# A change to a kernel

A Trainium2 kernel in raw Bass for eight cores. Each change is traced through the code before it is run; then its result is given, and at the end why.

## The inputs

From the reference program:

~~~python
kernel_name = 'mk_conv_preact_d1_conv_nchw192_9b1ea6'
_drawn_inputs = setup_inputs
def setup_inputs(seed: int = 0):
    np.random.seed(seed)
    _w = jnp.asarray
    def _rec_inputs():
        import jax
        import jax.numpy as jnp
        _gk = jax.random.key(seed)
        x = -0.0002221 + 1 * jax.random.normal(jax.random.fold_in(_gk, 1), (2, 192, 256, 256), jnp.float32)
        return x
    x = _rec_inputs()
    def _L0_conv_setup():
        import jax, jax.numpy as jnp
        import numpy as np
        DIM = 192
        HEADS = 8
        EPS = 1e-12
        def _l2norm(t):
            n = jnp.sqrt(jnp.sum(t * t, axis=-1, keepdims=True))
            return t / jnp.maximum(n, EPS)
        key = jax.random.key(seed)
        k1, k2, k3, k4 = jax.random.split(key, 4)
        b, c, h, w = (2, DIM, 256, 256)
        x = jax.random.normal(k1, (b, c, h, w), dtype=jnp.float32)
        qkv_w = jax.random.normal(k2, (3 * c, c), dtype=jnp.float32) * (1.0 / np.sqrt(c))
        dw_w = jax.random.normal(k3, (3 * c, 1, 3, 3), dtype=jnp.float32) * (1.0 / 3.0)
        proj_w = jax.random.normal(k4, (c, c), dtype=jnp.float32) * (1.0 / np.sqrt(c))
        temperature = jnp.ones((HEADS, 1, 1), dtype=jnp.float32)
        return {'x': x, 'qkv_w': qkv_w, 'dw_w': dw_w, 'proj_w': proj_w, 'temperature': temperature}
    _L0_conv_all = _L0_conv_setup()
    _L0_conv_in = {k: v for k, v in _L0_conv_all.items() if k in ('qkv_w', 'dw_w', 'proj_w', 'temperature', )}
    del _L0_conv_all
    return {
        "x": x,
        "L0_conv_qkv_w": _L0_conv_in["qkv_w"],
        "L0_conv_dw_w": _L0_conv_in["dw_w"],
        "L0_conv_proj_w": _L0_conv_in["proj_w"],
        "L0_conv_temperature": _L0_conv_in["temperature"],
    }
def setup_inputs(seed=0):
    import zlib
    import numpy as np
    out = dict(_drawn_inputs(seed))
    spreads = {'L0_conv_temperature': (1.0, 0.2)}
    factors = {}
    for name, (base, spread) in spreads.items():
        noise = np.random.default_rng([zlib.crc32(name.encode()), seed]).standard_normal(out[name].shape)
        drawn = base * np.exp(spread * noise) if base else spread * noise
        out[name] = jnp.asarray(drawn.astype(out[name].dtype))
    for name, factor in factors.items():
        out[name] = (out[name] * factor).astype(out[name].dtype)
    return out
~~~

## The kernel

This version passes the check below. Parts that the changes do not touch are left out, as marked.

~~~python
from contextlib import ExitStack
import numpy as np
from concourse import mybir
ALU = mybir.AluOpType
ACT = mybir.ActivationFunctionType
F32 = mybir.dt.float32
AX_X = mybir.AxisListType.X
CORES = 8
P = 128
BATCH, C, H, W = 2, 192, 256, 256
HEADS, HC = 8, 24
CHUNKS = 8
ROWS1 = H // CHUNKS
ROW_GROUPS, CHUNK_GROUPS = 2, 2
ROWS2 = ROWS1 // ROW_GROUPS
OWN = CHUNKS // CHUNK_GROUPS
REST = C - P
SETS1, SETS2 = ROWS1 + 2, ROWS2 + 2
PAD = W + 2
LQ, LK = HC * OWN, HC * CHUNKS
GROUP = 32
MAIN_HEADS = P // GROUP
EXTRA = GROUP - HC
OUT_COLS = W + W // 2
LATE_HEADS = [6, 7, 4, 5]
HALF_HEADS = {"rest": [6, 7, 6, 7], "extra": [4, 5, 4, 5]}
GROUPS = 32
GN_EPS, NORM_EPS = 1e-5, 1e-12
BN = 512
GN_ROWS = 16
GN_CHUNK = GN_ROWS * W
GN_PER_PARTITION = C * H // P
GN_PARTS = [(r, GN_ROWS) for r in range(0, GN_PER_PARTITION, GN_ROWS)][:-1] + [
    (GN_PER_PARTITION - 16, 8), (GN_PER_PARTITION - 8, 4), (GN_PER_PARTITION - 4, 4)]
X_SLOTS = CHUNKS + CHUNKS // 2
GN_RING = 4
BANK = 512
DMA = 16
TAPS = [(dy, dx) for dy in range(3) for dx in range(3)]
LAST = len(TAPS) - 1
CHUNK_HALVES, ROW_PAIRS = "own chunks, others", "even rows, odd rows"
TILES = {"k0": (8, C, None), "q0": (4, 0, None), "k_rest": (4, C + P, CHUNK_HALVES), "q_rest": (4, P, ROW_PAIRS),
         "v0": (8, 2 * C, None), "v_rest": (4, 2 * C + P, CHUNK_HALVES)}
NAMES = list(TILES)
SLOTS = {name: n for name, (n, _, _) in TILES.items()}
STAGE1, STAGE2 = NAMES[:4], NAMES[4:]
FIRST_SLOT = {name: sum(SLOTS[m] for m in NAMES[:i]) for i, name in enumerate(NAMES)}
ALL_SLOTS = sum(SLOTS.values())
QK_SLOTS = sum(SLOTS[m] for m in STAGE1)
USED_BY = {"k0": "v0", "q0": "v_rest"}
RING_OF = {v: k for k, v in USED_BY.items()} | {m: m for m in STAGE1}
DVE_TILES = ["k0", "q0", "k_rest"]
PRODUCTS = {m: 2 for m in DVE_TILES + STAGE2}
def products(m, r):
    return 0 if m in DVE_TILES and r == 0 else PRODUCTS[m]
def tap_count(m, r, k):
    return sum(len(TAPS) - products(m, n) for n in range(r)) + k - products(m, r) + 1
def made(m, r, n):
    return sum(products(m, i) for i in range(r)) + n + 1
def added(m, r, n):
    return sum(products(m, i) - 1 for i in range(r) if products(m, i)) + n
U_RING = {"k0": 4, "q0": 4, "k_rest": 4, "q_rest": 2}
def u_schedule():
    def fills(g):
        tiles = STAGE2 if g >= SETS1 else ["q_rest"] + DVE_TILES if g % 2 else DVE_TILES
        return [(g, m, j) for m in tiles for j in range(SLOTS[m] // 2)]
    first1 = fills(0) + fills(1) + fills(2)
    steps1 = [fills(r + 3) for r in range(ROWS1)]
    steps1[-1] += fills(SETS1 + 1) + fills(SETS1 + 2)
    steps2 = [fills(SETS1 + r + 3) if r + 3 < SETS2 else [] for r in range(ROWS2 + 1)]
    return first1, steps1, steps2
def fill_groups(r, fills):
    if r + 1 == ROWS1:
        return [[], [], [], fills[:2], fills[2:]]
    return [fills[2 * n:2 * n + 2] for n in range(4)] + [fills[8:]]
def small_fill_schedule():
    order = []
# ... lines 78 to 84 left out
                order += [("row_pair", r, 0)]
            if r == 2:
                order += [("bias", 0, 0)]
    return order
def late_schedule():
    order = [("attn", 0, j) for j in range(4)]
    for n in range(ROWS2):
        order += [(what, n, j) for what in ("attended", "projected") for j in range(4)]
    return order
CAUGHT_UP = 12
LATE_BANKS = 6
def attended_in(r):
    if r < 2:
        return []
    return [r - 2] if r < CAUGHT_UP else [r - 2, r - 1] if r == CAUGHT_UP else [r - 1]
def parted(r, fills):
    return [fills] if r == 2 else [fills[n:n + 2] for n in range(0, len(fills), 2)]
def conv_preact_core(nc, x_img, x_k, x_v, x_own, w_qkv_t, taps_in, proj_in, temperature, ident_in, group_avg_in, group_sel_in,
                     edge_mask_in, out):
    first_fills1, step_fills1, step_fills2 = u_schedule()
    u_order = first_fills1 + sum(step_fills1, []) + sum(step_fills2, [])
    u_index = {f: n for n, f in enumerate(u_order)}
    small_index = {f: n for n, f in enumerate(small_fill_schedule())}
    late_index = {f: n for n, f in enumerate(late_schedule())}
    def u_count(g, tile):
        return u_index[g, tile, SLOTS[tile] // 2 - 1] + 1
    def set_count(g):
        return max(n for f, n in u_index.items() if f[0] == g or f[:2] == (g + 1, "q_rest")) + 1
    def first_set(tile):
        return 0 if tile in STAGE1 else SETS1
    k_norms = nc.dram_tensor("k_norms", [C, CHUNKS], F32).ap()
    q_norms = nc.dram_tensor("q_norms", [C, OWN], F32).ap()
    with ExitStack() as ctx:
        nc.disable_value_cache = True
        ctx.enter_context(nc.allow_non_contiguous_dma("norms of a few KB are permuted"))
        def sb(name, shape, dt=F32):
            return ctx.enter_context(nc.sbuf_tensor(name, shape, dt))
        def sem(name):
            return ctx.enter_context(nc.semaphore(name))
        w_main, w_rest = sb("w_main", [P, 3 * C]), sb("w_rest", [P, 3 * C])
        taps = sb("taps", [P, len(TILES), 9])
# ... lines 126 to 148 left out
        result = sb("result", [P, 2, OWN, OUT_COLS])
        product_mem = sb("product_mem", [P, 16, W])
        u_start = {m: PAD * sum(U_RING[n] * SLOTS[n] for n in STAGE1[:i]) for i, m in enumerate(STAGE1)}
        u = {m: u_mem[:, u_start[o]:u_start[o] + U_RING[o] * SLOTS[m] * PAD].rearrange("p (q s w) -> p q s w", q=U_RING[o], w=PAD)
             for m, o in RING_OF.items()}
        def two(first, n):
            return [conv_mem[:, first:first + n], conv_mem[:, first + n:first + 2 * n]]
        result_slots = result[:, :, :, :].rearrange("p q s w -> p (q s w)").rearrange("p (s w) -> p s w", w=W)
# ... lines 157 to 161 left out
        product_of = {"k0": product_mem[:, 0:8], "q0": product_mem[:, 8:12], "k_rest": product_mem[:, 12:16],
                      "v0": product_mem[:, 0:8], "v_rest": product_mem[:, 8:12]}
        def conv_of(m, r):
            if m in STAGE1:
                return conv[m][r % 3]
            return conv[m][(r - 1) % 4] if r else conv[RING_OF[m]][(ROWS1 + r) % 3]
# ... lines 168 to 173 left out
        at_main = at[:, 0:CHUNKS]
        at_half = {"rest": at[:, CHUNKS:CHUNKS + OWN], "extra": at[:, CHUNKS + OWN:]}
        attended = [qk_mem[:, n * HEADS * W:(n + 1) * HEADS * W].rearrange("p (b w) -> p b w", b=4) for n in range(2)]
        proj = u_mem[:, u_start["k_rest"]:u_start["k_rest"] + HEADS * C].rearrange("p (h o) -> p h o", h=HEADS)
        v_extra = [u_mem[:, a:a + OWN * W].rearrange("p (s w) -> p s w", w=W)
                   for a in (u_start["k_rest"] + HEADS * C, u_start["k_rest"] + HEADS * C + OWN * W)]
        psum = ctx.enter_context(nc.psum_tensor("psum", [P, 8, BANK], F32))
        def small_bank(f):
            return psum[:, 2 + small_index[f] % 2, :]
        def late_bank(f):
            return psum[:, 2 + late_index[f] % LATE_BANKS, :]
        consts_loaded, late_consts_loaded = sem("consts_loaded"), sem("late_consts_loaded")
        gn_loaded = [sem(f"gn_loaded{q}") for q in range(GN_RING)]
        gn_read, gn_step, gn_dve = sem("gn_read"), sem("gn_step"), sem("gn_dve")
        gn_pe, gn_act = sem("gn_pe"), sem("gn_act")
        weights_scaled, bias_ready, pads_zeroed, diag_made = sem("weights_scaled"), sem("bias_ready"), sem("pads_zeroed"), sem("diag_made")
        x_loaded = [sem("x_loaded0"), sem("x_loaded1")]
        u_ready, u_evac = sem("u_ready"), sem("u_evac")
        product_made = {m: sem(f"product_made_{m}") for m in PRODUCTS}
        product_added = {m: sem(f"product_added_{m}") for m in PRODUCTS}
        taps_done = {m: sem(f"taps_done_{m}") for m in NAMES}
        small_ready, small_evac = sem("small_ready"), sem("small_evac")
        squared = sem("squared")
        scores_done = sem("scores_done")
        sums_ready, roots_ready, norms_ready, norm_step = sem("sums_ready"), sem("roots_ready"), sem("norms_ready"), sem("norm_step")
        norms_stored, scales_loaded = sem("norms_stored"), sem("scales_loaded")
        logits_ready, max_ready, exps_ready, soft_step, attn_ready = (sem("logits_ready"), sem("max_ready"), sem("exps_ready"),
                                                                     sem("soft_step"), sem("attn_ready"))
        proj_loaded, at_zeroed, attn_transposed = sem("proj_loaded"), sem("at_zeroed"), sem("attn_transposed")
        extra_copied = [sem("extra_copied0"), sem("extra_copied1")]
        half_attended, attended_made, projected, late_evac = (sem("half_attended"), sem("attended_made"), sem("projected"),
                                                              sem("late_evac"))
        input_copied = sem("input_copied")
        out_stored = [sem("out_stored0"), sem("out_stored1")]
        CONSTS, LATE_CONSTS, EXTRA_COPIES = 6, 3, 12
        squares = [(m, r, part) for r in range(ROWS1) for m in STAGE1 if m != "q_rest" or r % 2 == 0 for part in range(SLOTS[m] // 4)]
        squared_at = {square: n + 1 for n, square in enumerate(squares)}
        def used(engine, m, r):
            engine.wait_ge(small_ready, small_index[m, r, SLOTS[m] // 2 - 1 if m != "q_rest" else 1] + 1)
            engine.wait_ge(squared, squared_at[m, r, SLOTS[m] // 4 - 1])
        block = ctx.enter_context(nc.Block())
        @block.sync
        def _(sp):
            x_gn = x_img.rearrange("c h w -> (c h) w").rearrange("(p r) w -> p r w", p=P)
            def gn_load(k):
                r, n = GN_PARTS[k]
                sp.dma_start(gn_in[k % GN_RING][:, 0:n * W], x_gn[:, r:r + n, :]).then_inc(gn_loaded[k % GN_RING], DMA)
            def load_set(g):
                if g >= 2:
                    sp.wait_ge(u_ready, set_count(g - 2))
                source, t = (x_k, g) if g < SETS1 else (x_v, g - SETS1)
                sp.dma_start(x_ring[:, g % 2, :, :], source[:, t, :, :]).then_inc(x_loaded[g % 2], DMA)
            for k in range(GN_RING):
                gn_load(k)
            for k in range(GN_RING, len(GN_PARTS)):
                sp.wait_ge(gn_read, k - GN_RING + 1)
                gn_load(k)
            for tile, source in ((group_avg[:, :], group_avg_in), (group_sel[:, :, :], group_sel_in),
                                 (w_main[:, :], w_qkv_t[0:P, :]), (w_rest[0:REST, :], w_qkv_t[P:C, :]),
                                 (w_rest[REST:P, :], w_qkv_t[P:C, :]), (edge_mask[:, :, :], edge_mask_in)):
                sp.dma_start(tile, source).then_inc(consts_loaded, DMA)
            load_set(0)
            load_set(1)
            for tile, source in ((taps[:, :, :], taps_in), (ident[:, :], ident_in),
                                 (temp[:, :], temperature.partition_broadcast(LQ))):
                sp.dma_start(tile, source).then_inc(late_consts_loaded, DMA)
            def copy_input(r):
                sp.dma_start(out[:, r], x_own[:, r]).then_inc(input_copied, DMA)
            for g in range(2, SETS1 + 4):
                load_set(g)
                if g % 2 and 5 <= g < 5 + 2 * ROWS2:
                    copy_input((g - 5) // 2)
            def load_proj():
                sp.wait_ge(taps_done["k_rest"], tap_count("k_rest", ROWS1 - 1, LAST))
                sp.dma_start(proj, proj_in).then_inc(proj_loaded, DMA)
            def copy_extra(r, tile, sources):
                for rows, to in sources:
                    sp.dma_start(v_extra[r % 2][to:to + EXTRA], conv_of(tile, r)[rows[0]:rows[0] + EXTRA, rows[1]:rows[1] + OWN]).then_inc(
                        extra_copied[r % 2], DMA)
            def gather_extra(r):
                if r >= 2:
                    sp.wait_ge(attended_made, 4 * (r - 1))
                sp.wait_ge(taps_done["v0"], tap_count("v0", r, LAST))
                copy_extra(r, "v0", [((GROUP * j + HC, OWN * half), REST * half + (EXTRA * j if j < 3 else GROUP))
                                     for half in range(2) for j in range(4)])
                sp.wait_ge(taps_done["v_rest"], tap_count("v_rest", r, LAST))
                copy_extra(r, "v_rest", [((REST * half + GROUP * j + HC, 0), REST * half + GROUP + EXTRA * (j + 1))
                                         for half in range(2) for j in range(2)])
            def store_norms():
                sp.wait_ge(norms_ready, 1)
                inv = nrm[:, 3]
                at = FIRST_SLOT
                sp.dma_start(k_norms[0:P, :], inv[:, at["k0"]:at["k0"] + CHUNKS]).then_inc(norms_stored, DMA)
                for half in range(2):
                    sp.dma_start(k_norms[P:C, OWN * half:OWN * (half + 1)],
                                 inv[REST * half:REST * (half + 1), at["k_rest"]:at["k_rest"] + CHUNKS // 2]).then_inc(norms_stored, DMA)
                sp.dma_start(q_norms[0:P, :], inv[:, at["q0"]:at["q0"] + OWN]).then_inc(norms_stored, DMA)
                sp.dma_start(q_norms[P:C, :], inv[0:REST, at["q_rest"]:at["q_rest"] + OWN]).then_inc(norms_stored, DMA)
                sp.wait_ge(norms_stored, 5 * DMA)
                sp.dma_start(row_scale[:, :], q_norms.rearrange("(h c) s -> (c s) h", h=HEADS)).then_inc(scales_loaded, DMA)
                sp.wait_ge(small_ready, small_index["row_pair", ROWS1 - 2, 1] + 1)
                sp.dma_start(u_mem[0:LQ, u_start["q_rest"]:u_start["q_rest"] + HEADS * LK],
                             k_norms.rearrange("(o c) s -> o (c s)", o=1).partition_broadcast(LQ)).then_inc(scales_loaded, DMA)
            load_proj()
            for r in range(ROWS2 + 1):
                if r:
                    gather_extra(r - 1)
                if r + 4 < SETS2:
                    load_set(SETS1 + r + 4)
                if r == 1:
                    store_norms()
            for q in range(2):
                sp.wait_ge(out_stored[q], DMA * ROWS2 // 2)
        @block.gpsimd
        def _(pool):
            def add_product(m, r, n):
                pool.wait_ge(product_made[m], made(m, r, n))
                pool.dma_start(conv_of(m, r), product_of[m], accum_op=ALU.add).then_inc(product_added[m], DMA)
            def add_products(tiles, r):
                for n in range(1, max(PRODUCTS[m] for m in tiles)):
                    for m in tiles:
                        if n < PRODUCTS[m]:
                            add_product(m, r, n)
            def add_out(r):
                pool.wait_ge(late_evac, late_index["projected", r, 3] + 1)
                if r == 0:
                    pool.wait_ge(input_copied, DMA * ROWS2)
                pool.dma_start(out[:, r], result[:, r % 2], accum_op=ALU.add).then_inc(out_stored[r % 2], DMA)
            for r in range(1, ROWS1):
                add_products(DVE_TILES, r)
            for r in range(2):
                add_products(STAGE2, r)
            for r in range(ROWS2 + 1):
                if r + 2 < ROWS2:
                    add_products(STAGE2, r + 2)
                if r == 1:
                    pool.wait_ge(logits_ready, 1)
                    pool.memset(at, 0.0).then_inc(at_zeroed, 1)
                    pool.memset(logits_mem[0:LQ, HEADS * LK:], 0.0).then_inc(at_zeroed, 1)
                for n in attended_in(r):
                    add_out(n)
        @block.tensor
        def _(pe):
            pe.wait_ge(consts_loaded, CONSTS * DMA)
            pe.wait_ge(gn_dve, 1)
            pe.matmul(psum[:, 0, 0:2], group_avg[:, :], gn[:, 0:2], start=True, stop=True).then_inc(gn_pe, 1)
            pe.wait_ge(gn_dve, 2)
            pe.matmul(psum[:, 1, 0:2], group_sel[:, 0, :], gn[:, 4:6], start=True, stop=True)
            pe.matmul(psum[:, 1, 2:4], group_sel[:, 1, :], gn[:, 4:6], start=True, stop=True).then_inc(gn_pe, 1)
            pe.wait_ge(gn_dve, 4)
            pe.wait_ge(weights_scaled, 2)
            def biases(tiles, bank, at=0):
                for i, m in enumerate(tiles, at):
                    n, col, halves = TILES[m]
                    rows, parts = (REST, 2) if halves else (P, 1)
                    for half in range(parts):
                        bias = bank[rows * half:rows * (half + 1), i:i + 1]
                        pe.matmul(bias, w_main[:, col:col + rows], gn_shift[:, 0:1], start=True, stop=False)
                        mm = pe.matmul(bias, w_rest[0:REST, col:col + rows], gn_shift[0:REST, 1:2], start=False, stop=True)
                return mm
            biases(STAGE1[:1], psum[:, 2, :]).then_inc(gn_pe, 1)
            seen = set()
            def first_conv(fills):
                for pair in (fills[n:n + 2] for n in range(0, len(fills), 2)):
                    last = []
                    for g, m, j in pair:
                        f = u_index[g, m, j]
                        if g not in seen:
                            seen.add(g)
                            pe.wait_ge(x_loaded[g % 2], DMA * (g // 2 + 1))
                        if f >= 2:
                            pe.wait_ge(u_evac, f - 1)
                        n, col, halves = TILES[m]
                        bank = psum[:, f % 2, :]
                        s = 4 * (j // 2) + j % 2
                        parts = [(bank, P, s, g)]
                        if halves == CHUNK_HALVES:
                            parts = [(bank[REST * half:REST * (half + 1)], REST, OWN * half + s, g) for half in range(2)]
                        elif halves == ROW_PAIRS:
                            parts = [(bank[REST * half:REST * (half + 1)], REST, s, g - 1 + half) for half in range(2)]
                        for to, width, s, x_set in parts:
                            pe.matmul(to, w_main[:, col:col + width], x_ring[:, x_set % 2, s:s + 3:2, :], start=True, stop=False)
                        last.append((parts, col))
                    for parts, col in last:
                        for to, width, s, x_set in parts:
                            rows, slot = slice(REST * (s % 2), REST * (s % 2 + 1)), CHUNKS + s // 2
                            mm = pe.matmul(to, w_rest[rows, col:col + width], x_ring[rows, x_set % 2, slot:slot + 2, :],
                                           start=False, stop=True)
                        mm.then_inc(u_ready, 1)
            def free_small(f):
                if small_index[f] >= 2:
                    pe.wait_ge(small_evac, small_index[f] - 1)
# ... lines 366 to 376 left out
            def convolved(m, r):
                if m in DVE_TILES:
                    pe.wait_ge(taps_done[m], tap_count(m, r, LAST))
                if m == "q_rest":
                    pe.wait_ge(small_evac, small_index["row_pair", r, 1] + 1)
# ... lines 382 to 405 left out
            def by_pixels(r, fills):
                groups = fill_groups(r, fills)
                first_conv(groups[0])
                to_pixels("k0", r, (0, 1))
                first_conv(groups[1])
                to_pixels("k0", r, (2, 3))
                first_conv(groups[2])
                to_pixels("q0", r, (0, 1))
                first_conv(groups[3])
                to_pixels("k_rest", r, (0, 1))
                first_conv(groups[4])
                if r % 2 == 0:
                    convolve_row_pair(r, 1)
                    to_pixels("q_rest", r, (0, 1))
                elif r + 1 < ROWS1:
                    convolve_row_pair(r + 1, 0)
                make_scores(r)
# ... lines 423 to 436 left out
            def free_late(f):
                if late_index[f] >= LATE_BANKS:
                    pe.wait_ge(late_evac, late_index[f] - LATE_BANKS + 1)
# ... lines 440 to 466 left out
            def attend_half(n, phase):
# ... lines 468 to 471 left out
                else:
                    pe.wait_ge(half_attended, 4 * (n + 1))
                for s in range(OWN):
                    for j in range(4):
# ... lines 476 to 480 left out
                        if s == OWN - 1:
                            mm.then_inc(attended_made if phase else half_attended, 1)
            def project(n):
                if n == 0:
                    pe.wait_ge(proj_loaded, DMA)
                order = [(h, j, half) for j in range(4) for half, h in enumerate((j, LATE_HEADS[j]))]
                for i, (h, j, half) in enumerate(order):
                    if half == 0:
                        pe.wait_ge(late_evac, late_index["attended", n, j] + 1)
                    for s in range(OWN):
                        f, rows = ("projected", n, s), slice(GROUP * s, GROUP * s + HC)
                        if i == 0:
                            free_late(f)
                        mm = pe.matmul(late_bank(f)[:, 0:W], proj[rows, h, 0:P], attended[n % 2][rows, j, W * half:W * (half + 1)],
                                       start=i == 0, stop=i == HEADS - 1)
                        if i == HEADS - 1:
                            mm.then_inc(projected, 1)
                for i, (h, j, half) in enumerate(order):
                    for s in range(OWN):
                        f, rows = ("projected", n, s), slice(GROUP * s, GROUP * s + HC)
                        for e in range(2):
                            px = W * half + P * e
                            mm = pe.matmul(late_bank(f)[REST * e:REST * (e + 1), W:OUT_COLS], proj[rows, h, P:C],
                                           attended[n % 2][rows, j, px:px + P], start=i == 0, stop=i == HEADS - 1)
                            if i == HEADS - 1:
                                mm.then_inc(projected, 1)
            by_pixels(ROWS1 - 1, step_fills2[0])
            for r in range(1, ROWS2 + 1):
                parts = parted(r, step_fills2[r])
                first_conv(sum(parts[0:1], []))
                if r == 2:
                    transpose_attn()
                for i, n in enumerate(attended_in(r)):
                    attend_main(n)
                    attend_half(n, 0)
                    if i == 0:
                        first_conv(sum(parts[1:2], []))
                    attend_half(n, 1)
                    if i == 0:
                        first_conv(sum(parts[2:], []))
                    project(n)
                if not attended_in(r):
                    first_conv(sum(parts[1:], []))
        @block.scalar
        def _(act):
            def take_u(fills):
                for g, m, j in fills:
                    if g == SETS1 and j == 0:
                        act.wait_ge(bias_ready, 5)
                    if g == 0 and m == STAGE1[1] and j == 0:
                        act.wait_ge(bias_ready, 4)
                    f, t = u_index[g, m, j], g - first_set(m)
                    place = g % 4 if m != "q_rest" else g // 2 % 2
                    if j == 0 and g >= 4:
                        before = g - 4
                        if m == "q_rest":
                            act.wait_ge(small_ready, small_index["row_pair", before - 1, 1] + 1)
                        else:
                            tile, row, rows = (RING_OF[m], before, ROWS1) if before < SETS1 else (m, before - SETS1, ROWS2)
                            if row >= rows:
                                act.wait_ge(taps_done[tile], tap_count(tile, rows - 1, 5 if row == rows else LAST))
                            else:
                                if products(tile, row):
                                    act.wait_ge(product_made[tile], made(tile, row, products(tile, row) - 1))
                                row, k = (row - 1, 5) if products(tile, row) == 3 else (row, 2)
                                act.wait_ge(taps_done[tile], tap_count(tile, row, k))
                    act.wait_ge(u_ready, f + 1)
                    s0 = 4 * (j // 2) + j % 2
                    rows = u[m][:, place, s0:s0 + 3:2, 1:W + 1]
                    bank = psum[:, f % 2, :].rearrange("p (s w) -> p s w", s=2)
                    first = 1 if m == "q_rest" else 0
                    if t in (first, (SETS1 if m in STAGE1 else SETS2) - 1):
                        edge = 0 if t == first else 1
                        for s in range(2):
                            slot = FIRST_SLOT[m] + s0 + 2 * s
                            ins = act.activation(rows[:, s], bank[:, s], ACT.Identity, bias=edge_bias[:, edge, slot:slot + 1])
                    else:
                        i = NAMES.index(m)
                        ins = act.activation(rows, bank, ACT.Identity, bias=u_bias[:, i:i + 1])
                    ins.then_inc(u_evac, 1)
# ... lines 561 to 581 left out
            def take_row_pair(r, j):
                if j == 0 and r >= 2:
                    used(act, "q_rest", r - 2)
                f = ("row_pair", r, j)
                act.wait_ge(small_ready, small_index[f] + 1)
                act.activation(conv["q_rest"][0][:, 2 * j:2 * j + 2, :], small_bank(f).rearrange("p (s w) -> p s w", s=2),
                               ACT.Identity).then_inc(small_evac, 1)
# ... lines 589 to 627 left out
            def begin_products(tiles, r):
                for m in tiles:
                    product(m, r, 0)
                    product(m, r, 1)
            def end_products(tiles, r):
                for m in tiles:
                    for n in range(2, PRODUCTS[m]):
                        product(m, r, n)
# ... lines 636 to 705 left out
            def take_attn():
                act.wait_ge(at_zeroed, 2)
                for j in range(4):
                    act.wait_ge(attn_transposed, 4 * (j + 1))
                    act.activation(at[:, OWN * j:OWN * (j + 1), :].rearrange("p i (s c) -> p i s c", s=OWN)[:, :, :, 0:HC],
                                   late_bank(("attn", 0, j))[:, 0:OWN * LQ].rearrange("p (i c s) -> p i s c", i=OWN, s=OWN),
                                   ACT.Identity).then_inc(late_evac, 1)
            def take_attended(n):
                act.wait_ge(attended_made, 4 * (n + 1))
                if n >= 2:
                    act.wait_ge(projected, 12 * (n - 1))
                for j in range(4):
                    act.activation(attended[n % 2][:, j, :], late_bank(("attended", n, j)), ACT.Identity).then_inc(late_evac, 1)
            def take_out(n):
                if n >= 2:
                    act.wait_ge(out_stored[n % 2], DMA * (n // 2))
                act.wait_ge(projected, 12 * (n + 1))
                for s in range(OWN):
                    act.activation(result[:, n % 2, s, :], late_bank(("projected", n, s))[:, 0:OUT_COLS], ACT.Identity).then_inc(late_evac, 1)
            def exps():
                act.wait_ge(max_ready, 1)
                for h in range(HEADS):
                    ins = act.activation(logits[:, h, :], logits[:, h, :], ACT.Exp, bias=soft[:, 1, h:h + 1],
                                         accum_out=soft[:, 2, h:h + 1])
                ins.then_inc(exps_ready, 1)
            take_step(ROWS1 - 1, step_fills2[0])
            act.wait_ge(sums_ready, 1)
            act.activation(nrm[:, 0], sumsq[:, :], ACT.Sqrt).then_inc(roots_ready, 1)
            begin_products(STAGE2, 2)
            end_products(STAGE2, 2)
            for r in range(1, ROWS2 + 1):
                parts = parted(r, step_fills2[r])
                take_u(sum(parts[0:1], []))
                if r == 2:
                    take_attn()
                for i, n in enumerate(attended_in(r)):
                    if i == 0:
                        take_u(sum(parts[1:2], []))
                    take_attended(n)
                    if i == 0:
                        take_u(sum(parts[2:], []))
                    take_out(n)
                if not attended_in(r):
                    take_u(sum(parts[1:], []))
                if r == 1:
                    exps()
                if r + 2 < ROWS2:
                    begin_products(STAGE2, r + 2)
                    end_products(STAGE2, r + 2)
        @block.vector
        def _(dve):
            at = 0
            for k, (_, n) in enumerate(GN_PARTS):
                dve.wait_ge(gn_loaded[k % GN_RING], DMA * (k // GN_RING + 1))
                for j in range(n * W // BN):
                    ins = dve.bn_stats(bn[:, at, :], gn_in[k % GN_RING][:, BN * j:BN * (j + 1)])
                    at += 1
                ins.then_inc(gn_read, 1)
            dve.wait_ge(gn_read, len(GN_PARTS))
            dve.bn_aggr(gn[:, 0:2], bn.rearrange("p k s -> p (k s)")).then_inc(gn_dve, 1)
            rows = u_mem[:, :].rearrange("p (r w) -> p r w", w=PAD)
# ... lines 767 to 769 left out
            dve.wait_ge(gn_dve, 1)
            dve.tensor_copy(gn[:, 4:5], psum[:, 0, 0:1]).then_inc(gn_step, 1)
            dve.tensor_tensor(gn[:, 2:3], gn[:, 0:1], psum[:, 0, 0:1], ALU.subtract).then_inc(gn_step, 1)
            dve.wait_ge(gn_step, 2)
            dve.scalar_tensor_tensor(gn[:, 5:6], gn[:, 2:3], gn[:, 2:3], gn[:, 1:2], ALU.mult, ALU.add).then_inc(gn_dve, 1)
            dve.wait_ge(gn_pe, 2)
            group = psum[:, 1, 0:4].rearrange("p (k v) -> p v k", v=2)
            dve.tensor_scalar(gn[:, 6:8], group[:, 1], GN_EPS, None, ALU.add).then_inc(gn_dve, 1)
            dve.tensor_scalar(gn_shift[:, :], group[:, 0], -1.0, None, ALU.mult)
            dve.wait_ge(gn_act, 1)
            dve.reciprocal(gn[:, 10:12], gn[:, 8:10]).then_inc(gn_step, 1)
            dve.wait_ge(gn_step, 3)
            dve.tensor_tensor(gn[:, 10:12], gn[:, 10:12], gn[:, 6:8], ALU.mult).then_inc(gn_step, 1)
            dve.wait_ge(gn_step, 4)
            dve.tensor_tensor(gn[:, 10:12], gn[:, 10:12], gn[:, 8:10], ALU.add).then_inc(gn_step, 1)
            dve.wait_ge(gn_step, 5)
            dve.tensor_scalar(gn[:, 12:14], gn[:, 10:12], 0.5, None, ALU.mult).then_inc(gn_step, 1)
            dve.wait_ge(gn_step, 6)
            dve.reciprocal(gn_scale[:, :], gn[:, 12:14]).then_inc(gn_dve, 1)
            dve.wait_ge(consts_loaded, CONSTS * DMA)
            dve.wait_ge(gn_dve, 4)
            dve.tensor_scalar(w_main[:, :], w_main[:, :], gn_scale[:, 0:1], None, ALU.mult).then_inc(weights_scaled, 1)
            dve.tensor_scalar(w_rest[:, :], w_rest[:, :], gn_scale[:, 1:2], None, ALU.mult).then_inc(weights_scaled, 1)
            for part, bank in ((slice(0, 1), 2), (slice(1, len(STAGE1)), 3)):
                dve.wait_ge(gn_pe, 3 + part.start)
                dve.tensor_copy(u_bias[:, part], psum[:, bank, part]).then_inc(bias_ready, 1)
                dve.wait_ge(bias_ready, 1 + 2 * part.start)
                for i, m in list(enumerate(STAGE1))[part]:
# ... lines 798 to 805 left out
                    ins = dve.tensor_scalar(pair_diag[:, ahead, dx, :], ident[:, :], taps[:, i, k:k + 1], None, ALU.mult)
            ins.then_inc(diag_made, 1)
            dve.wait_ge(diag_made, 1)
            for ahead in range(2):
                for dx in range(3):
                    k, a, b = TAPS.index((1, dx)), slice(REST, P), slice(0, REST)
                    rows, cols = (a, b) if ahead == 0 else (b, a)
                    ins = dve.tensor_scalar(pair_diag[rows, ahead, dx, cols], ident[rows, rows], taps[rows, i, k:k + 1], None, ALU.mult)
            ins.then_inc(diag_made, 1)
            def tap(m, r, k):
                g, (dy, dx) = first_set(m) + r, TAPS[k]
                acc = conv_of(m, r)
                if k == products(m, r):
                    if k:
                        dve.wait_ge(product_added[m], DMA * added(m, r, k - 1))
                else:
                    dve.wait_ge(taps_done[m], tap_count(m, r, k - 1))
                if dx == 0 and (dy == 2 or r == 0) or (k == products(m, r) and r == 0):
                    dve.wait_ge(u_evac, u_count(g + dy, m))
                i = NAMES.index(m)
                if k == 0:
                    dve.tensor_scalar(acc, u[m][:, (g + dy) % 4, :, dx:dx + W], taps[:, i, k:k + 1], None, ALU.mult).then_inc(
                        taps_done[m], 1)
                    return
                dve.scalar_tensor_tensor(acc, u[m][:, (g + dy) % 4, :, dx:dx + W], taps[:, i, k:k + 1], acc, ALU.mult,
                                         ALU.add).then_inc(taps_done[m], 1)
            for dy in range(3):
                for m in DVE_TILES:
# ... lines 834 to 840 left out
            def small(ins, semaphore, n):
                ins.then_inc(semaphore, 1)
                dve.wait_ge(semaphore, n)
            def sum_squares():
                dve.wait_ge(squared, len(squares))
                a = FIRST_SLOT["q_rest"]
                dve.tensor_reduce(sumsq[:, 0:a], sq_part[:, 0:a, :], AX_X, ALU.add)
                small(dve.tensor_reduce(sumsq[:, a:], sq_part[:, a:, 0:ROWS1 // 2], AX_X, ALU.add), norm_step, 1)
                small(dve.tensor_copy(odd_sumsq[:, :], sumsq[REST:P, a:]), norm_step, 2)
                dve.tensor_tensor(sumsq[0:REST, a:], sumsq[0:REST, a:], odd_sumsq[:, :], ALU.add).then_inc(sums_ready, 1)
            def norms():
                dve.wait_ge(roots_ready, 1)
                small(dve.tensor_scalar(nrm[:, 1], nrm[:, 0], NORM_EPS, None, ALU.max), norm_step, 3)
                small(dve.reciprocal(nrm[:, 2], nrm[:, 1]), norm_step, 4)
                small(dve.tensor_tensor(nrm[:, 2], nrm[:, 2], sumsq[:, :], ALU.mult), norm_step, 5)
                small(dve.tensor_tensor(nrm[:, 2], nrm[:, 2], nrm[:, 1], ALU.add), norm_step, 6)
                small(dve.tensor_scalar(nrm[:, 2], nrm[:, 2], 0.5, NORM_EPS, ALU.mult, ALU.max), norm_step, 7)
                dve.reciprocal(nrm[:, 3], nrm[:, 2]).then_inc(norms_ready, 1)
            def make_logits():
# ... lines 860 to 865 left out
                small(ins, logits_ready, 1)
                small(dve.tensor_reduce(soft[:, 0], logits[:, :, :], AX_X, ALU.max), soft_step, 2)
                dve.tensor_scalar(soft[:, 1], soft[:, 0], -1.0, None, ALU.mult).then_inc(max_ready, 1)
            def divide():
                dve.wait_ge(exps_ready, 1)
                small(dve.reciprocal(soft[:, 3], soft[:, 2]), soft_step, 3)
                dve.tensor_tensor(logits[:, :, :], logits[:, :, :],
                                  soft[:, 3].rearrange("p (h o) -> p h o", o=1).to_broadcast([LQ, HEADS, LK]), ALU.mult).then_inc(attn_ready, 1)
            later = {(1, 2): sum_squares, (1, 3): norms, (1, LAST): make_logits, (2, 4): divide}
            for r in range(ROWS2):
                order = [(m, k) for k in range(len(TAPS)) for m in STAGE2 if k >= products(m, r)]
                if r == ROWS2 - 1:
                    order = [(m, k) for m in STAGE2 for k in range(products(m, r), len(TAPS))]
                for m, k in order:
                    tap(m, r, k)
                    if m == STAGE2[-1] and (r, k) in later:
                        later[r, k]()
def chunk_order(group):
    own = list(range(OWN * group, OWN * (group + 1)))
    return own + [s for s in range(CHUNKS) if s not in own]
def v_channels():
    main = [list(range(HC * h, HC * (h + 1))) for h in range(HEADS)]
    extra = main[4] + main[5]
    parts = [main[h] + extra[EXTRA * n:EXTRA * (n + 1)] for n, h in enumerate((0, 1, 2, 3, 6, 7))]
    return np.array(sum(parts, []))
def edge_masks(order, row_group):
    mask = np.ones((P, 2, ALL_SLOTS), np.float32)
    for m in NAMES:
        first, last = (True, True) if m in STAGE1 else (row_group == 0, row_group == ROW_GROUPS - 1)
        for half in range(2):
# ... lines 896 to 904 left out
def kernel(x, L0_conv_qkv_w, L0_conv_dw_w, L0_conv_proj_w, L0_conv_temperature):
# ... lines 906 to 929 left out
    def by_set(chunks):
        rows = np.stack(chunks, axis=2)
        rest = np.concatenate([rows[P:, :, 0::2], rows[P:, :, 1::2]])
        return np.ascontiguousarray(np.concatenate([rows[:P], rest], axis=2))
# ... lines 934 to 951 left out
    args = [nc.dram_tensor(name, a.shape, F32, kind="ExternalInput").ap() for name, a in in_maps[0].items()]
    out_dram = nc.dram_tensor("out_dram", (P, ROWS2, OWN, OUT_COLS), F32, kind="ExternalOutput").ap()
# ... lines 954 to 956 left out
    for (b, own, r0), result in zip(places, results):
# ... lines 958 to 964 left out
~~~

## The check

Each version is built for the chip and then run in the instruction-level simulator with its race detector on. The run must end, and the outputs must be finite and agree with the reference within bounds. A version can fail by a data race, a semaphore race, a deadlock, NaN or inf, wrong values, a read of memory that it has not written, or a refusal by the build. The simulator fills memory that was never written with NaN and refuses most reads of bytes that still belong to an earlier tile.

## Change 1, to the kernel above

~~~diff
--- before.py
+++ after.py
@@ -55,6 +55,8 @@
     return 0 if m in DVE_TILES and r == 0 else PRODUCTS[m]
 def tap_count(m, r, k):
     return sum(len(TAPS) - products(m, n) for n in range(r)) + k - products(m, r) + 1
+def half_taps(m, half, k):
+    return tap_count(m, ROWS2 - 1, k) + half * (len(TAPS) - products(m, ROWS2 - 1))
 def made(m, r, n):
     return sum(products(m, i) for i in range(r)) + n + 1
 def added(m, r, n):
@@ -91,7 +93,8 @@
     for n in range(ROWS2):
         order += [(what, n, j) for what in ("attended", "projected") for j in range(4)]
     return order
-CAUGHT_UP = 12
+CAUGHT_UP = ROWS2 - 1
+LAST_ROW = ROWS2 - 1
 LATE_BANKS = 6
 def attended_in(r):
     if r < 2:
@@ -181,6 +184,8 @@
         def small_bank(f):
             return psum[:, 2 + small_index[f] % 2, :]
         def late_bank(f):
+            if f[:2] == ("projected", LAST_ROW) and f[2] >= 2:
+                return psum[:, f[2] - 2, :]
             return psum[:, 2 + late_index[f] % LATE_BANKS, :]
         consts_loaded, late_consts_loaded = sem("consts_loaded"), sem("late_consts_loaded")
         gn_loaded = [sem(f"gn_loaded{q}") for q in range(GN_RING)]
@@ -246,19 +251,26 @@
             def load_proj():
                 sp.wait_ge(taps_done["k_rest"], tap_count("k_rest", ROWS1 - 1, LAST))
                 sp.dma_start(proj, proj_in).then_inc(proj_loaded, DMA)
-            def copy_extra(r, tile, sources):
+            v0_extra = [((GROUP * j + HC, OWN * half), REST * half + (EXTRA * j if j < 3 else GROUP)) for half in range(2) for j in range(4)]
+            v_rest_extra = [((REST * half + GROUP * j + HC, 0), REST * half + GROUP + EXTRA * (j + 1)) for half in range(2) for j in range(2)]
+            def copy_extra(r, tile, sources, px=slice(0, W)):
                 for rows, to in sources:
-                    sp.dma_start(v_extra[r % 2][to:to + EXTRA], conv_of(tile, r)[rows[0]:rows[0] + EXTRA, rows[1]:rows[1] + OWN]).then_inc(
-                        extra_copied[r % 2], DMA)
+                    sp.dma_start(v_extra[r % 2][to:to + EXTRA, :, px],
+                                 conv_of(tile, r)[rows[0]:rows[0] + EXTRA, rows[1]:rows[1] + OWN, px]).then_inc(extra_copied[r % 2], DMA)
             def gather_extra(r):
                 if r >= 2:
                     sp.wait_ge(attended_made, 4 * (r - 1))
                 sp.wait_ge(taps_done["v0"], tap_count("v0", r, LAST))
-                copy_extra(r, "v0", [((GROUP * j + HC, OWN * half), REST * half + (EXTRA * j if j < 3 else GROUP))
-                                     for half in range(2) for j in range(4)])
+                copy_extra(r, "v0", v0_extra)
                 sp.wait_ge(taps_done["v_rest"], tap_count("v_rest", r, LAST))
-                copy_extra(r, "v_rest", [((REST * half + GROUP * j + HC, 0), REST * half + GROUP + EXTRA * (j + 1))
-                                         for half in range(2) for j in range(2)])
+                copy_extra(r, "v_rest", v_rest_extra)
+            def gather_last():
+                sp.wait_ge(attended_made, 4 * (LAST_ROW - 1))
+                for e in range(2):
+                    sp.wait_ge(taps_done["v0"], half_taps("v0", e, LAST))
+                    copy_extra(LAST_ROW, "v0", v0_extra, slice(P * e, P * (e + 1)))
+                    sp.wait_ge(taps_done["v_rest"], half_taps("v_rest", e, LAST))
+                    copy_extra(LAST_ROW, "v_rest", v_rest_extra, slice(P * e, P * (e + 1)))
             def store_norms():
                 sp.wait_ge(norms_ready, 1)
                 inv = nrm[:, 3]
@@ -276,7 +288,9 @@
                              k_norms.rearrange("(o c) s -> o (c s)", o=1).partition_broadcast(LQ)).then_inc(scales_loaded, DMA)
             load_proj()
             for r in range(ROWS2 + 1):
-                if r:
+                if r - 1 == LAST_ROW:
+                    gather_last()
+                elif r:
                     gather_extra(r - 1)
                 if r + 4 < SETS2:
                     load_set(SETS1 + r + 4)
@@ -295,7 +309,7 @@
                         if n < PRODUCTS[m]:
                             add_product(m, r, n)
             def add_out(r):
-                pool.wait_ge(late_evac, late_index["projected", r, 3] + 1)
+                pool.wait_ge(late_evac, late_index["projected", r, 3] + (5 if r == LAST_ROW else 1))
                 if r == 0:
                     pool.wait_ge(input_copied, DMA * ROWS2)
                 pool.dma_start(out[:, r], result[:, r % 2], accum_op=ALU.add).then_inc(out_stored[r % 2], DMA)
@@ -504,8 +518,57 @@
                                            attended[n % 2][rows, j, px:px + P], start=i == 0, stop=i == HEADS - 1)
                             if i == HEADS - 1:
                                 mm.then_inc(projected, 1)
+            def attend_last(e):
+                r, px, late = LAST_ROW, slice(P * e, P * (e + 1)), slice(W + P * e, W + P * (e + 1))
+                v0, v_rest, extra = conv_of("v0", r), conv_of("v_rest", r), v_extra[r % 2]
+                pe.wait_ge(taps_done["v0"], half_taps("v0", e, LAST))
+                for s in range(CHUNKS):
+                    for j in range(4):
+                        f, rows = ("attended", r, j), slice(GROUP * j, GROUP * j + HC)
+                        if s == 0 and e == 0:
+                            free_late(f)
+                        pe.matmul(late_bank(f)[:, px], at_main[rows, s, :], v0[rows, s, px], start=s == 0, stop=s == CHUNKS - 1)
+                pe.wait_ge(taps_done["v_rest"], half_taps("v_rest", e, LAST))
+                pe.wait_ge(extra_copied[r % 2], EXTRA_COPIES * DMA * (r // 2 + 1 + e))
+                for phase in range(2):
+                    if phase:
+                        pe.wait_ge(half_attended, 4 * (r + 1 + e))
+                    for s in range(OWN):
+                        for j in range(4):
+                            rest = (j < 2) == (phase == 0)
+                            to = j if phase == 0 else (j + 2) % 4
+                            rows = slice(GROUP * j, GROUP * j + HC)
+                            mm = pe.matmul(late_bank(("attended", r, to))[:, late], at_half["rest" if rest else "extra"][rows, s, :],
+                                           (v_rest if rest else extra)[rows, s, px], start=phase == 0 and s == 0, stop=phase == 1 and s == OWN - 1)
+                            if s == OWN - 1:
+                                mm.then_inc(attended_made if phase else half_attended, 1)
+            def project_last(e):
+                r = LAST_ROW
+                order = [(h, j, half) for j in range(4) for half, h in enumerate((j, LATE_HEADS[j]))]
+                if e == 0:
+                    pe.wait_ge(u_evac, len(u_order))
+                for i, (h, j, half) in enumerate(order):
+                    if half == 0:
+                        pe.wait_ge(late_evac, late_index["attended", r, j] + 1 + 4 * e)
+                    px = slice(W * half + P * e, W * half + P * (e + 1))
+                    for s in range(OWN):
+                        f, rows = ("projected", r, s), slice(GROUP * s, GROUP * s + HC)
+                        if i == 0 and e == 0 and s < 2:
+                            free_late(f)
+                        mm = pe.matmul(late_bank(f)[:, P * e:P * (e + 1)], proj[rows, h, 0:P], attended[r % 2][rows, j, px],
+                                       start=i == 0, stop=i == HEADS - 1)
+                        if i == HEADS - 1:
+                            mm.then_inc(projected, 1)
+                for i, (h, j, half) in enumerate(order):
+                    px = slice(W * half + P * e, W * half + P * (e + 1))
+                    for s in range(OWN):
+                        f, rows = ("projected", r, s), slice(GROUP * s, GROUP * s + HC)
+                        mm = pe.matmul(late_bank(f)[REST * e:REST * (e + 1), W:OUT_COLS], proj[rows, h, P:C], attended[r % 2][rows, j, px],
+                                       start=i == 0, stop=i == HEADS - 1)
+                        if i == HEADS - 1:
+                            mm.then_inc(projected, 1)
             by_pixels(ROWS1 - 1, step_fills2[0])
-            for r in range(1, ROWS2 + 1):
+            for r in range(1, ROWS2):
                 parts = parted(r, step_fills2[r])
                 first_conv(sum(parts[0:1], []))
                 if r == 2:
@@ -521,6 +584,9 @@
                     project(n)
                 if not attended_in(r):
                     first_conv(sum(parts[1:], []))
+            for e in range(2):
+                attend_last(e)
+                project_last(e)
         @block.scalar
         def _(act):
             def take_u(fills):
@@ -733,7 +799,7 @@
             act.activation(nrm[:, 0], sumsq[:, :], ACT.Sqrt).then_inc(roots_ready, 1)
             begin_products(STAGE2, 2)
             end_products(STAGE2, 2)
-            for r in range(1, ROWS2 + 1):
+            for r in range(1, ROWS2):
                 parts = parted(r, step_fills2[r])
                 take_u(sum(parts[0:1], []))
                 if r == 2:
@@ -752,6 +818,18 @@
                 if r + 2 < ROWS2:
                     begin_products(STAGE2, r + 2)
                     end_products(STAGE2, r + 2)
+            r = LAST_ROW
+            act.wait_ge(projected, 12 * (r - 1))
+            for e in range(2):
+                act.wait_ge(attended_made, 4 * (r + 1 + e))
+                for j in range(4):
+                    act.activation(attended[r % 2][:, j, :].rearrange("p (b e w) -> p b e w", b=2, e=2)[:, :, e],
+                                   late_bank(("attended", r, j)).rearrange("p (b e w) -> p b e w", b=2, e=2)[:, :, e],
+                                   ACT.Identity).then_inc(late_evac, 1)
+            act.wait_ge(out_stored[r % 2], DMA * (r // 2))
+            act.wait_ge(projected, 12 * r + 16)
+            for s in range(2):
+                act.activation(result[:, r % 2, s, :], late_bank(("projected", r, s))[:, 0:OUT_COLS], ACT.Identity).then_inc(late_evac, 1)
         @block.vector
         def _(dve):
             at = 0
@@ -812,6 +890,19 @@
                     rows, cols = (a, b) if ahead == 0 else (b, a)
                     ins = dve.tensor_scalar(pair_diag[rows, ahead, dx, cols], ident[rows, rows], taps[rows, i, k:k + 1], None, ALU.mult)
             ins.then_inc(diag_made, 1)
+            def half_tap(m, half, k):
+                g, (dy, dx), first = SETS1 + LAST_ROW, TAPS[k], products(m, LAST_ROW)
+                px = slice(P * half, P * (half + 1))
+                acc = conv_of(m, LAST_ROW)[:, :, px]
+                if k > first:
+                    dve.wait_ge(taps_done[m], half_taps(m, half, k - 1))
+                elif half == 0:
+                    dve.wait_ge(product_added[m], DMA * added(m, LAST_ROW, k - 1))
+                if dx == 0 and dy == 2:
+                    dve.wait_ge(u_evac, u_count(g + dy, m))
+                i = NAMES.index(m)
+                dve.scalar_tensor_tensor(acc, u[m][:, (g + dy) % 4, :, dx + P * half:dx + P * (half + 1)], taps[:, i, k:k + 1], acc, ALU.mult,
+                                         ALU.add).then_inc(taps_done[m], 1)
             def tap(m, r, k):
                 g, (dy, dx) = first_set(m) + r, TAPS[k]
                 acc = conv_of(m, r)
@@ -872,14 +963,20 @@
                 dve.tensor_tensor(logits[:, :, :], logits[:, :, :],
                                   soft[:, 3].rearrange("p (h o) -> p h o", o=1).to_broadcast([LQ, HEADS, LK]), ALU.mult).then_inc(attn_ready, 1)
             later = {(1, 2): sum_squares, (1, 3): norms, (1, LAST): make_logits, (2, 4): divide}
-            for r in range(ROWS2):
+            for r in range(LAST_ROW):
                 order = [(m, k) for k in range(len(TAPS)) for m in STAGE2 if k >= products(m, r)]
-                if r == ROWS2 - 1:
-                    order = [(m, k) for m in STAGE2 for k in range(products(m, r), len(TAPS))]
                 for m, k in order:
                     tap(m, r, k)
                     if m == STAGE2[-1] and (r, k) in later:
                         later[r, k]()
+            for half in range(2):
+                for k in range(products("v0", LAST_ROW), len(TAPS)):
+                    for m in STAGE2:
+                        half_tap(m, half, k)
+            dve.wait_ge(out_stored[LAST_ROW % 2], DMA * (LAST_ROW // 2))
+            dve.wait_ge(projected, 12 * LAST_ROW + 16)
+            for s in range(2, OWN):
+                dve.tensor_copy(result[:, LAST_ROW % 2, s, :], late_bank(("projected", LAST_ROW, s))[:, 0:OUT_COLS]).then_inc(late_evac, 1)
 def chunk_order(group):
     own = list(range(OWN * group, OWN * (group + 1)))
     return own + [s for s in range(CHUNKS) if s not in own]
~~~

### Trace

**Step 1. The diff, hunk by hunk.**
- `half_taps` gives `taps_done` targets for the last row cut into two pixel halves.
- `CAUGHT_UP` goes from 12 to 15, `LAST_ROW = 15`: the order of `attended_in` changes.
- `late_bank`: outputs 2 and 3 of the last row move to PSUM banks 0 and 1.
- SP: `copy_extra` takes a pixel slice, and `gather_last` copies into `v_extra[1]` in two halves, on `extra_copied[1]`.
- Pool: `add_out(15)` waits for four more of `late_evac`.
- PE: `attend_last` and `project_last`; the loop stops at r = 15.
- ACT: a tail for row 15, with two outputs.
- DVE: `half_tap`, then two result copies.

**Step 2. Schedule.** `attended_in(r)` gives [r-2] for r = 2..14, [13, 14] at 15 and [15] at 16. PE and ACT loop to 15, covering rows 0..14; Pool still loops to 16. `step_fills2[r]` is filled while r+3 < 18, so r = 15 and 16 are empty and dropping r = 16 loses no fill. The ring `conv[m][(r - 1) % 4]` puts row 15 where row 11 was. ACT begins row 15's products at r = 13, after `take_attended(11)`, so attending row 11 comes first. The waits inside `product` are left out. No cycle shows in the printed lines.

**Step 3. Tap counts.** Stage 2 tiles have two products, so each row has 7 taps. After row 14 `taps_done` is 105. Half 0 runs k = 2..8 to 112, half 1 to 119. `half_taps(m, 0, 8)` = 105+8-2+1 = 112, and half 1 gives 119. Half 1's first tap has no wait of its own, but half 0 on the same engine already waited for `product_added`, and its columns are disjoint from half 0's. `u_evac` is awaited at dy = 2, dx = 0; rows dy = 0 and 1 were awaited for earlier output rows. Half 1 reads u columns dx+128 to dx+256, at most 258 = PAD. In bounds.

**Step 4. PSUM banks.** Late indices of row 15 are 124..127 attended and 128..131 projected. Attended banks are 6, 7, 2, 3; projected are 4, 5, and 0, 1 by the new line. Can banks 0 and 1 still hold first-convolution output? `pe.wait_ge(u_evac, len(u_order))` closes that. For 128 and 129, `free_late` waits for 123 and 124, which covers the previous users 122 and 123.

**Step 5. Does PE half 1 write attended banks while ACT reads half 0?** `project_last(0)` waits for `late_evac` 125..128, all four half 0 copies, and it precedes `attend_last(1)` on PE. Closed. A second `start` clears the bits over the bank but, as the Trainium skill's PSUM page states, not the data, and the earlier groups in that bank have ended, so their sums remain.

**Step 6. Row tiles.** In the main and phase 0 matmuls row tile j writes bank j. Phase 1 writes bank (j+2)%4 behind `half_attended` 4*(16+e) = 64 or 68; the totals are 60 before, then 64 and 68. In the projection row tile s always writes bank s's own. No two row tiles meet unordered.

**Step 7. Other counts.** `attended_made` is 60 after row 14, then 64 and 68; ACT waits for 64 and 68. `projected` is 180 after row 14, plus 8 per half = 196 = 12*15+16. `late_evac` is 124 + 8 + 4 = 136; Pool waits for 131+5 = 136, the total, so the mix of ACT and DVE increments is harmless there. `project_last(1)` waits for 129..132, and the result copies cannot increment until 196 projections are done, so only ACT's attended copies meet it. `out_stored[1]` needs 16*7, rows 1..13. ACT's `attended[1]` write waits for 168, row 13's projection. All agree.

**Step 8. `extra_copied[1]`.** Odd rows 1..13 give 7*12*16 = 1344. `gather_last` issues 12 DMAs for e = 0 (to 1536) and 12 for e = 1 (to 1728). PE waits for `EXTRA_COPIES * DMA * (r // 2 + 1 + e)`: 1536, then 1728. Can half 1's DMAs contribute to 1536 while a half 0 DMA is in flight?

SP's lines: `sp.wait_ge(attended_made, 56)`; for e = 0 `taps_done["v0"]` 112, eight DMAs, `taps_done["v_rest"]` 112, four DMAs; for e = 1 `taps_done["v0"]` 119, eight DMAs, and so on. SP never waits on `extra_copied`. The only gate before half 1's copies is DVE's taps.

**Step 9. Does DVE's half 1 depend on PE having passed the 1536 wait?** `half_tap(m, 1, k)` waits on `taps_done` only, except `u_evac` at dy = 2, whose target half 0 had already met. Nothing there follows `attend_last(0)`. Thus DVE may reach 119 and SP may issue half 1's DMAs while PE has not yet taken the 1536 wait and half 0's DMAs are unfinished.

The Trainium skill's DMA page says that completions are not FIFO per issuing engine, and that two DMAs in flight on one semaphore let a wait pass on the later one's increments. So 1536 can be made of, say, 11 half 0 copies and one half 1 copy.

**Step 10. Was this guarded before?** `gather_extra(r)` waits for `attended_made >= 4*(r-1)`, which means row r-2 is fully attended. PE attends row r-2 only after the copies it uses, so a later set on the same semaphore follows the earlier wait (the wait line itself is in the left-out part of `attend_half`). The two semaphores by `r % 2` served that. `gather_last` makes this wait once, before e = 0, and puts both halves on one semaphore. The new pair has no such order.

Is it also a data race? PE's half 0 reads `extra[rows, s, 0:128]` and relies on the ambiguous count, so unordered bytes would follow. The first fault is the wait itself. In likely timing fourteen DVE taps separate the halves and half 0 lands first, so values could still come out right; a detector that follows ordering rather than luck reports it.

**Step 11. Remaining places.** `v_extra[1]` was last read by row 13, covered by 56. DVE copies from PSUM into SBUF are legal, and its two result slots differ from ACT's. The final SP wait of 8*16 per `out_stored` is unchanged.

**Step 12. Weighing.** Banks, counts and schedule agree. The one fault is the 1536 wait on `extra_copied[1]`, which half 1's increments can meet, with no line ordering them after it. The forecast is a semaphore race; the remaining doubt is whether the detector reports it when half 0's copies happen to land early.

Verdict before the run: it fails with a semaphore race (chance of passing: 22 in 100).

### Result

The version failed with a semaphore race.

~~~text
SemaphoreRace: PE (I-7476) waits for semaphore $154 extra_copied1 >= 1536, which can be met by SP (I-464) (incremented it to 1360), SP (I-465) (incremented it to 1376), SP (I-466) (incremented it to 1392), SP (I-467) (incremented it to 1408), SP (I-468) (incremented it to 1424), SP (I-469) (incremented it to 1440), SP (I-470) (incremented it to 1456), SP (I-471) (incremented it to 1472), SP (I-473) (incremented it to 1488), SP (I-474) (incremented it to 1504), SP (I-475) (incremented it to 1520), SP (I-476) (incremented it to 1536) and also by SP (I-466) (incremented it to 1392), SP (I-467) (incremented it to 1408), SP (I-468) (incremented it to 1424), SP (I-469) (incremented it to 1440), SP (I-470) (incremented it to 1456), SP (I-471) (incremented it to 1472), SP (I-473) (incremented it to 1488), SP (I-474) (incremented it to 1504), SP (I-475) (incremented it to 1520), SP (I-476) (incre
~~~

## Trying a fix

Steps 8 to 10 found this fault: PE's wait for extra_copied1 >= 1536 counts half 0's twelve copies, I-464 to I-476 without I-472; the alternative list, cut off, omits I-464 and I-465, leaving room for half 1 increments. Half 1 needs its own semaphore, which keeps the overlap.

~~~diff
--- before.py
+++ after.py
@@ -206,5 +206,5 @@
                                                                      sem("soft_step"), sem("attn_ready"))
         proj_loaded, at_zeroed, attn_transposed = sem("proj_loaded"), sem("at_zeroed"), sem("attn_transposed")
-        extra_copied = [sem("extra_copied0"), sem("extra_copied1")]
+        extra_copied = [sem("extra_copied0"), sem("extra_copied1"), sem("extra_copied_last")]
         half_attended, attended_made, projected, late_evac = (sem("half_attended"), sem("attended_made"), sem("projected"),
                                                               sem("late_evac"))
@@ -254,8 +254,9 @@
             v0_extra = [((GROUP * j + HC, OWN * half), REST * half + (EXTRA * j if j < 3 else GROUP)) for half in range(2) for j in range(4)]
             v_rest_extra = [((REST * half + GROUP * j + HC, 0), REST * half + GROUP + EXTRA * (j + 1)) for half in range(2) for j in range(2)]
-            def copy_extra(r, tile, sources, px=slice(0, W)):
+            def copy_extra(r, tile, sources, px=slice(0, W), half=0):
                 for rows, to in sources:
                     sp.dma_start(v_extra[r % 2][to:to + EXTRA, :, px],
-                                 conv_of(tile, r)[rows[0]:rows[0] + EXTRA, rows[1]:rows[1] + OWN, px]).then_inc(extra_copied[r % 2], DMA)
+                                 conv_of(tile, r)[rows[0]:rows[0] + EXTRA, rows[1]:rows[1] + OWN, px]).then_inc(
+                                     extra_copied[r % 2 + half], DMA)
             def gather_extra(r):
                 if r >= 2:
@@ -269,7 +270,7 @@
                 for e in range(2):
                     sp.wait_ge(taps_done["v0"], half_taps("v0", e, LAST))
-                    copy_extra(LAST_ROW, "v0", v0_extra, slice(P * e, P * (e + 1)))
+                    copy_extra(LAST_ROW, "v0", v0_extra, slice(P * e, P * (e + 1)), e)
                     sp.wait_ge(taps_done["v_rest"], half_taps("v_rest", e, LAST))
-                    copy_extra(LAST_ROW, "v_rest", v_rest_extra, slice(P * e, P * (e + 1)))
+                    copy_extra(LAST_ROW, "v_rest", v_rest_extra, slice(P * e, P * (e + 1)), e)
             def store_norms():
                 sp.wait_ge(norms_ready, 1)
@@ -530,5 +531,5 @@
                         pe.matmul(late_bank(f)[:, px], at_main[rows, s, :], v0[rows, s, px], start=s == 0, stop=s == CHUNKS - 1)
                 pe.wait_ge(taps_done["v_rest"], half_taps("v_rest", e, LAST))
-                pe.wait_ge(extra_copied[r % 2], EXTRA_COPIES * DMA * (r // 2 + 1 + e))
+                pe.wait_ge(extra_copied[r % 2 + e], EXTRA_COPIES * DMA * (1 if e else r // 2 + 1))
                 for phase in range(2):
                     if phase:
~~~

For row 15, r % 2 + e selects extra_copied[1] for half 0 and the new semaphore for half 1. The first ends at 1344 + 192 = 1536 and the second at 192, so each wait needs every increment its semaphore receives. Earlier rows keep their indices. The cost is one more semaphore. A hidden fault in the tail's PSUM or evacuation order remains possible, but the recounted banks and totals agree, so a pass is likely. Chance of passing: 87 in 100.

The patched version passed the check.

The pass bears out the cause: with half 1 counted on `extra_copied_last`, the check reports neither this race nor another fault; the patched version was not run on a chip. The patch cures the fault and adds no wait, so half 1's copies may still be issued before PE's half 0 wait. It gives up one more semaphore and no part of the change. The hidden fault that the forecast allowed for did not show.

## Why change 1 failed

Increments that a `>=` wait does not count are safe when ordered after that wait or after the increments it counts, and half 1's had neither order; the Trainium skill's DMA page adds that two DMAs in flight on one semaphore can let a wait pass early. In `gather_extra`, `sp.wait_ge(attended_made, 4 * (r - 1))` held each slot's next set back. By that page a chip could be harmed, PE reading stale `v_extra`; no run shows it.

The trace in hindsight. The forecast was right, and steps 8 and 9 decided it. One detail in step 10 is imprecise: "fourteen DVE taps separate the halves". That holds between the two halves' copies of one tile. Half 1's first copies wait only for `v0`'s seventh tap, the thirteenth of that half in the alternating order, so thirteen taps lie between half 0's last gate and half 1's first. Step 10 also leaned on the left-out part of `attend_half`, and said so. The doubt in step 12, whether the detector would report a count that lucky timing fills correctly, is settled: it did. Steps 3 to 7 recount correctly, and the patched version keeps the lines they examine unchanged.

To carry over. When one batch of DMA copies is split into two on the same semaphore, check that something orders the second batch's issue after the consumer's wait for the first or after the increments which that wait counts, or give the second batch its own semaphore; otherwise later completions can fill the earlier count.
